# A change to a kernel

A Trainium2 kernel in Tile for eight cores. Each change is traced through the code before it is run; then its result is given, and at the end why.

## The inputs

From the reference program:

~~~python
kernel_name = 'mk_seq_preln_d1_jaxref_r4_7a8758'
~~~

The reference program's inputs, by name, type and shape, before any split over the cores:

~~~text
L0_attn_x_bld: bfloat16 [2, 2048, 256]
L0_attn_Wq: bfloat16 [256, 16, 64]
L0_attn_Wkv_down: bfloat16 [256, 64]
L0_attn_Wk_up: bfloat16 [64, 16, 64]
L0_attn_Wv_up: bfloat16 [64, 16, 64]
L0_attn_Wout: bfloat16 [16, 64, 256]
L0_ffn_router_W: bfloat16 [2, 256, 6]
L0_ffn_router_b: bfloat16 [2, 6]
L0_ffn_gate_bias: bfloat16 [2, 6]
L0_ffn_exp_Wup: bfloat16 [6, 256, 256]
L0_ffn_exp_bup: bfloat16 [6, 256]
L0_ffn_exp_Wg: bfloat16 [6, 256, 256]
L0_ffn_exp_bg: bfloat16 [6, 256]
L0_ffn_exp_Wdown: bfloat16 [6, 256, 256]
L0_ffn_exp_bdown: bfloat16 [6, 256]
L0_ffn_share_Wup: bfloat16 [256, 512]
L0_ffn_share_bup: bfloat16 [512]
L0_ffn_share_Wg: bfloat16 [256, 256]
L0_ffn_share_bg: bfloat16 [256]
L0_ffn_share_Wdown: bfloat16 [256, 256]
L0_ffn_share_bdown: bfloat16 [256]
L0_ffn_norm_w: bfloat16 [2, 256]
~~~

## The kernel

This version passes the check below.

~~~python
import concourse.bass as bass
from concourse import mybir
BF = mybir.dt.bfloat16
F = mybir.dt.float32
R = mybir.dt.float32r
H = mybir.dt.float16
AF = mybir.ActivationFunctionType
ALU = mybir.AluOpType
AX = mybir.AxisListType
GROUPS = [list(range(8))]
NE = 6
FIT = 128 * 64 - 0.5
ET = mybir.EngineType
def input_shard_spec():
    return {"L0_attn_x_bld": ("core_a", None, None)}
def kernel(tc, ins, outs):
    nc = tc.nc
    A = {k.replace("L0_attn_", "").replace("L0_ffn_", ""): v for k, v in ins.items()}
    out = outs[0]
    x = A["x_bld"]
    pid = nc.partition_id()
    jj = pid % 4
    with (
        tc.manual_schedule(engines={ET.PE, ET.Activation, ET.DVE, ET.Pool}),
        tc.sbuf_pool(name="w", bufs=1) as W,
        tc.sbuf_pool(name="wk", bufs=2) as wk,
        tc.sbuf_pool(name="sm", bufs=4) as sm,
        tc.psum_pool(name="ps_f", bufs=2) as ps_f,
    ):
        with (
            tc.sbuf_pool(name="ap", bufs=1) as AP,
            tc.sbuf_pool(name="pp", bufs=4) as ppool,
            tc.psum_pool(name="ps_s", bufs=2) as ps_s,
            tc.psum_pool(name="ps_o", bufs=2) as ps_o,
        ):
            xT = AP.tile([128, 2, 2048], BF, name="xT")
            xt = AP.tile([128, 16, 256], BF, name="xt")
            xtv = x.rearrange("b (k p) d -> b p k d", p=128)
            wqT = AP.tile([128, 8, 256], BF, name="wqT")
            wkv = AP.tile([128, 2, 64], BF, name="wkv")
            wku = AP.tile([64, 1024], BF, name="wku")
            xo = W.tile([128, 4, 256], BF, name="xo")
            xv = x.rearrange("b (t i f) d -> b i t f d", i=128, f=4)
            def load_rows(c):
                nc.sync.dma_start(out=xt[:, 4 * c:4 * c + 4, :], in_=xtv[0, :, 4 * c:4 * c + 4, :])
            def load_cols(c):
                nc.sync.dma_start_transpose(out=xT[:, :, 512 * c:512 * c + 512], in_=x[0, 512 * c:512 * c + 512, :])
            def load_wq(q):
                nc.sync.dma_start_transpose(out=wqT[:, 4 * q:4 * q + 4, :], in_=A["Wq"].rearrange("d h c -> d (h c)")[:, 512 * q:512 * q + 512])
            idf = W.tile([128, 128], F, name="idf")
            nc.gpsimd.memset(idf[:], 0.0)
            nc.gpsimd.affine_select(out=idf[:], in_=idf[:], compare_op=ALU.not_equal, fill=1.0, base=0, pattern=[[-1, 128]], channel_multiplier=1)
            nc.gpsimd.dma_start(out=xo[:], in_=xv[0, :, :, bass.ds(jj, 1), :].rearrange("i t f d -> i t (f d)"))
            nc.scalar.dma_start(out=xt[:, 0:4, :], in_=xtv[0, :, 0:4, :])
            nc.scalar.dma_start(out=wkv[:], in_=A["Wkv_down"].rearrange("(k p) c -> p k c", p=128))
            nc.scalar.dma_start(out=wku[:], in_=A["Wk_up"].rearrange("c h k -> c (h k)"))
            load_wq(0)
            load_cols(0)
            load_rows(1)
            load_cols(1)
            load_wq(1)
            wvu = AP.tile([64, 1024], BF, name="wvu")
            nc.sync.dma_start(out=wvu[:], in_=A["Wv_up"].rearrange("c h k -> c (h k)"))
            wo = AP.tile([128, 8, 256], BF, name="wo")
            nc.sync.dma_start(out=wo[:], in_=A["Wout"].rearrange("(m a) k o -> (a k) m o", a=2))
            for c in (2, 3):
                load_rows(c)
                load_cols(c)
            wgb = AP.tile([128, 14, 256], BF, name="wgb")
            nc.sync.dma_start(out=wgb[:, 12:14, :], in_=A["share_Wg"].rearrange("(k p) i -> p k i", p=128))
            wupT = AP.tile([128, 2, 1536], BF, name="wupT")
            supT = AP.tile([128, 4, 256], BF, name="supT")
            nc.sync.dma_start_transpose(out=supT[:], in_=A["share_Wup"][:, :])
            ewu = A["exp_Wup"].rearrange("e h i -> (e h) i")
            for c in range(3):
                nc.sync.dma_start(out=wgb[:, 4 * c:4 * c + 4, :], in_=A["exp_Wg"][2 * c:2 * c + 2, :, :].rearrange("e (k p) i -> p (e k) i", p=128))
                nc.sync.dma_start_transpose(out=wupT[:, :, 512 * c:512 * c + 512], in_=ewu[512 * c:512 * c + 512, :])
            rw = AP.tile([128, 2, 2, 6], BF, name="rw")
            nc.sync.dma_start(out=rw[:], in_=A["router_W"].rearrange("j (k p) e -> p j k e", p=128))
            bias_r = AP.tile([30, 128], BF, name="bias_r")
            nc.sync.dma_start(out=bias_r[0:12, :], in_=A["exp_bup"].rearrange("e (f p) -> (e f) p", p=128))
            nc.sync.dma_start(out=bias_r[12:24, :], in_=A["exp_bg"].rearrange("e (f p) -> (e f) p", p=128))
            nc.sync.dma_start(out=bias_r[24:28, :], in_=A["share_bup"].rearrange("(f p) -> f p", p=128))
            nc.sync.dma_start(out=bias_r[28:30, :], in_=A["share_bg"].rearrange("(f p) -> f p", p=128))
            bd = AP.tile([7, 256], BF, name="bd")
            nc.sync.dma_start(out=bd[0:6, :], in_=A["exp_bdown"][:, :])
            nc.sync.dma_start(out=bd[6:7, :], in_=A["share_bdown"].rearrange("(a o) -> a o", a=1))
            rb_b = W.tile([128, 12], BF, name="rb_b")
            nc.sync.dma_start(out=rb_b[:], in_=A["router_b"].rearrange("(a j) e -> a (j e)", a=1).to_broadcast([128, 12]))
            gb_b = W.tile([128, 12], BF, name="gb_b")
            nc.sync.dma_start(out=gb_b[:], in_=A["gate_bias"].rearrange("(a j) e -> a (j e)", a=1).to_broadcast([128, 12]))
            nw = W.tile([128, 512], BF, name="nw")
            nc.sync.dma_start(out=nw[:], in_=A["norm_w"].rearrange("(a j) e -> a (j e)", a=1).to_broadcast([128, 512]))
            wup = W.tile([128, 12, 256], R, name="wup")
            sup = W.tile([128, 2, 512], R, name="sup")
            wgm = W.tile([128, 16, 256], R, name="wgm")
            wd = W.tile([128, 14, 256], R, name="wd")
            def load_ffn(n):
                if n == 0:
                    nc.gpsimd.dma_start(out=sup[:], in_=A["share_Wup"].rearrange("(k p) i -> p k i", p=128))
                elif n == 4:
                    nc.gpsimd.dma_start(out=wd[:, 12:14, :], in_=A["share_Wdown"].rearrange("(k p) i -> p k i", p=128))
                else:
                    dst, nm, e0 = (wup, "exp_Wup", 2 * n - 2) if n < 4 else (wd, "exp_Wdown", 2 * n - 10)
                    nc.gpsimd.dma_start(out=dst[:, 2 * e0:2 * e0 + 4, :], in_=A[nm][e0:e0 + 2, :, :].rearrange("e (k p) i -> p (e k) i", p=128))
            idb = AP.tile([128, 128], BF, name="idb")
            mone = AP.tile([128, 1], F, name="mone")
            nc.vector.memset(mone[:], -1.0)
            ones1 = AP.tile([128, 1], F, name="ones1")
            nc.gpsimd.memset(ones1[:], 1.0)
            idh = W.tile([128, 128], H, name="idh")
            onesm = AP.tile([128, 128], BF, name="onesm")
            zz = AP.tile([128, 512], BF, name="zz")
            nc.vector.memset(zz[:], 0.0)
            nc.vector.memset(onesm[:], 1.0 / 256)
            mhalf = W.tile([128, 8], F, name="mhalf")
            nc.vector.memset(mhalf[:], -0.5)
            bk = AP.tile([128, 8, 128], BF, name="bk")
            nc.vector.memset(bk[:], 0.0)
            nc.vector.tensor_copy(idb[:], idf[:])
            nc.vector.tensor_copy(idh[:], idf[:])
            lat1 = AP.tile([128, 16, 66], H, name="lat1")
            nc.gpsimd.memset(lat1[:, :, 64:66], 1.0)
            tri = AP.tile([128, 32, 4], H, name="tri")
            nc.gpsimd.memset(tri[:], 1.0)
            nc.gpsimd.affine_select(out=tri[:].rearrange("p u f -> p (u f)"), in_=tri[:].rearrange("p u f -> p (u f)"), compare_op=ALU.is_ge, fill=0.0, base=0, pattern=[[1, 128]], channel_multiplier=-1)
            mask = AP.tile([128, 32], H, name="mask")
            nc.gpsimd.tensor_copy(mask[:], tri[:, :, bass.ds(jj, 1)].rearrange("p u f -> p (u f)"))
            pdiag = {}
            for r in (1, 2, 3):
                for k in range(2):
                    pdiag[r, k] = AP.tile([128, 2, 4, 128], H, name=f"pd{r}_{k}")
            bv = AP.tile([128, 8, 128], BF, name="bv")
            def clear(r):
                for k in range(2):
                    nc.gpsimd.memset(pdiag[r, k][:, :, :, 0:32 * r], 0.0)
            clear(1)
            clear(2)
            held_now = [False]
            ready = set()
            holding = {}
            def ff(shape, dt=F):
                held_now[0] = True
                return ps_f.tile(shape, dt, tag="ff", name="ff")
            live = []
            def advance(n=3):
                done = 0
                for g in list(live):
                    if done == n:
                        break
                    if not holding.get(id(g)) and sum(holding.values()) >= 2:
                        continue
                    held_now[0] = False
                    res = next(g, live)
                    done += res != "blocked"
                    if res is live:
                        live.remove(g)
                        holding.pop(id(g), None)
                    else:
                        holding[id(g)] = held_now[0]
            def until(*what):
                while not ready.issuperset(what):
                    advance()
            def need(*what):
                while not ready.issuperset(what):
                    yield "blocked"
            def flush():
                while live:
                    advance()
            def rsqrt(dst, src, mul, eps, n):
                ve = sm.tile([128, 4], F, tag="ve", name="ve")
                nc.vector.tensor_scalar(ve[:, 0:n], src, mul, eps, op0=ALU.mult, op1=ALU.add)
                nc.gpsimd.tensor_tensor(dst, ve[:, 0:n], mhalf[:, 0:n], op=ALU.pow)
            def stats(mv, src):
                st = sm.tile([128, 6], F, tag="st", name="st")
                nc.vector.bn_stats(st[:], src)
                nc.vector.bn_aggr(mv, st[:])
            qT = AP.tile([128, 4, 8, 128], H, name="qT")
            latT = AP.tile([128, 16, 128], H, name="latT")
            M = AP.tile([128, 2, 8, 128], H, name="M")
            wkc = AP.tile([128, 2, 2, 64], H, name="wkc")
            N = W.tile([128, 8, 256], H, name="N")
            mvo = sm.tile([128, 4, 2], F, tag="mvo", bufs=1, name="mvo")
            rso = sm.tile([128, 4], F, tag="rso", bufs=1, name="rso")
            early = [True]
            ffn = [False]
            def copy2(dst, src):
                (nc.scalar.copy if early[0] else nc.vector.tensor_copy)(dst, src)
            def keys(c, rs=None):
                if rs is None:
                    mv = sm.tile([128, 4, 2], F, tag="mvk", name="mv")
                    rs = sm.tile([128, 4], F, tag="rsk", name="rs")
                    for i in range(0, 4, 2):
                        st = [sm.tile([128, 6], F, tag="st", name="st") for _ in range(2)]
                        for k in range(2):
                            nc.vector.bn_stats(st[k][:], xt[:, 4 * c + i + k, :])
                        for k in range(2):
                            nc.vector.bn_aggr(mv[:, i + k, :], st[k][:])
                        if i == 0:
                            yield
                    rsqrt(rs[:], mv[:, :, 1], 1.0, 1e-5, 4)
                    rs = rs[:]
                    yield
                pl = ff([128, 4, 128])
                for i in range(4):
                    kt = 4 * c + i
                    for k in range(2):
                        nc.tensor.matmul(pl[:, i, :], xT[:, k, 128 * kt:128 * kt + 128], wkc[:, k, :, :].rearrange("p d c -> p (d c)"), start=(k == 0), stop=(k == 1))
                yield
                ld = wk.tile([128, 4, 128], H, tag="ld", name="ld")
                nc.vector.tensor_tensor(ld[:], pl[:], rs.unsqueeze(2).to_broadcast([128, 4, 128]), op=ALU.mult)
                nc.gpsimd.tensor_copy(lat1[:, 4 * c:4 * c + 4, 0:64], ld[:, :, 0:64])
                yield
                if not early[0]:
                    yield
                pt = ff([128, 4, 128], H)
                for i in range(4):
                    nc.tensor.transpose(pt[:, i, :], ld[:, i, :], idh[:])
                yield
                copy2(latT[:, 4 * c:4 * c + 4, :], pt[:])
                ready.add(("k", c))
            def q_block(t, mean=None, rstd=None):
                n = {0: 0, 1: 0, 2: 1, 3: 2}[t]
                if mean is None:
                    yield from need("own")
                mean = mvo[:, n, 0:1] if mean is None else mean
                rstd = rso[:, n:n + 1] if rstd is None else rstd
                xn = wk.tile([128, 256], H, tag="xn", name="xn")
                nc.vector.tensor_scalar(xn[:], xo[:, t, :], mean, rstd, op0=ALU.subtract, op1=ALU.mult)
                yield
                if not early[0]:
                    yield
                pt = ff([128, 2, 128], H)
                for k in range(2):
                    nc.tensor.transpose(pt[:, k, :], xn[:, 128 * k:128 * k + 128], idh[:])
                yield
                xnT = wk.tile([128, 2, 128], H, tag="xnT", name="xnT")
                copy2(xnT[:], pt[:])
                yield
                if not early[0]:
                    yield
                for q in range(2):
                    yield from need(("M", q))
                    pq = ff([128, 4, 128])
                    for m in range(4):
                        for k in range(2):
                            nc.tensor.matmul(pq[:, m, :], M[:, k, 4 * q + m, :], xnT[:, k, :], start=(k == 0), stop=(k == 1))
                    yield
                    nc.vector.tensor_copy(qT[:, t, 4 * q:4 * q + 4, :], pq[:])
                    if not early[0]:
                        yield
                    ready.add(("q", t, q))
            def prep_out():
                nc.gpsimd.memset(bv[:], 0.0)
                pv = ff([128, 8, 64], BF)
                for m in range(8):
                    nc.tensor.transpose(pv[:, m, :], wvu[:, 128 * m:128 * m + 128], idb[0:64, 0:64])
                yield
                nc.vector.tensor_copy(bv[0:64, :, 0:64], pv[0:64, :, :])
                nc.vector.tensor_copy(bv[64:128, :, 64:128], pv[64:128, :, :])
                yield
                yield
                for q in range(4):
                    pn = ff([128, 2, 256])
                    for m in range(2):
                        nc.tensor.matmul(pn[:, m, :], bv[:, 2 * q + m, :], wo[:, 2 * q + m, :], start=True, stop=True)
                    yield
                    nc.vector.tensor_copy(N[:, 2 * q:2 * q + 2, :], pn[:])
                    yield
                ready.add("N")
            rwf = W.tile([128, 2, 2, 6], F, name="rwf")
            biasb = AP.tile([128, 30], BF, name="biasb")
            bias = W.tile([128, 30], F, name="bias")
            bgm = W.tile([128, 8, 2], F, name="bgm")
            bdr = W.tile([7, 256], R, name="bdr")
            iota = W.tile([128, 8], F, name="iota")
            def gblk(u):
                return 2 * u if u < 6 else 12
            def bup_col(u):
                return 2 * u if u < 6 else 24 + 2 * (u - 6)
            def prep_ffn():
                nc.vector.tensor_copy(rwf[:], rw[:])
                nc.gpsimd.iota(iota[:], pattern=[[1, 8]], base=0, channel_multiplier=0, allow_small_or_imprecise_dtypes=True)
                pb = ff([128, 30], BF)
                nc.tensor.transpose(pb[:], bias_r[:], idb[0:30, 0:30])
                nc.vector.tensor_copy(bdr[:], bd[:])
                yield
                nc.vector.tensor_copy(biasb[:], pb[:])
                nc.vector.tensor_copy(bias[:], biasb[:])
                yield
                pm = ff([128, 8, 2])
                for u in range(8):
                    for f in range(2):
                        for k in range(2):
                            c = bup_col(u) + k
                            nc.tensor.matmul(pm[:, u, f:f + 1], wgb[:, gblk(u) + k, 128 * f:128 * f + 128], biasb[:, c:c + 1], start=(k == 0), stop=(k == 1))
                    if u == 3:
                        yield
                        held_now[0] = True
                yield
                nc.vector.tensor_tensor(bgm[:, 0:6, :], pm[:, 0:6, :], bias[:, 12:24].rearrange("p (u f) -> p u f", f=2), op=ALU.add)
                nc.vector.tensor_tensor(bgm[:, 6:8, :], pm[:, 6:8, :], bias[:, 28:30].unsqueeze(1).to_broadcast([128, 2, 2]), op=ALU.add)
                ready.add("f")
            def merge(units):
                for u in units:
                    pm = ff([128, 2, 256])
                    for hb in range(2):
                        for k in range(2):
                            lhs = wupT[:, k, 256 * u + 128 * hb:256 * u + 128 * hb + 128] if u < 6 else supT[:, 2 * (u - 6) + k, 128 * hb:128 * hb + 128]
                            nc.tensor.matmul(pm[:, hb, :], lhs, wgb[:, gblk(u) + k, :], start=(k == 0), stop=(k == 1))
                        yield
                        held_now[0] = hb == 0
                    (nc.scalar.copy if ffn[0] else nc.vector.tensor_copy)(wgm[:, 2 * u:2 * u + 2, :], pm[:])
                    yield
                if units[-1] == 3:
                    ready.add("m")
            x2 = W.tile([128, 4, 256], F, name="x2")
            xf = W.tile([128, 4, 256], F, name="xf")
            XF = W.tile([128, 2, 2, 256], F, name="XF")
            XR = W.tile([128, 2, 2, 256], R, name="XR")
            xTf = [XF[:, X] for X in range(2)]
            xTr = [XR[:, X] for X in range(2)]
            OT = [W.tile([128, 8, 128], H, name=f"OT{i}") for i in range(2)]
            def turn(t, key="x"):
                X, tb = divmod(t, 2)
                pt = ff([128, 2, 128])
                for k in range(2):
                    nc.tensor.transpose(pt[:, k, :], xf[:, t, 128 * k:128 * k + 128], idf[:])
                yield
                if ffn[0]:
                    nc.scalar.copy(xTr[X][:, :, 128 * tb:128 * tb + 128], pt[:])
                nc.vector.tensor_copy(xTf[X][:, :, 128 * tb:128 * tb + 128], pt[:])
                if not ffn[0]:
                    nc.gpsimd.tensor_copy(xTr[X][:, :, 128 * tb:128 * tb + 128], xTf[X][:, :, 128 * tb:128 * tb + 128])
                ready.add((key, t))
            steps = []
            for t in (1, 0, 2, 3):
                order = list(range(4 * t + 4))
                for g in range(2):
                    for n, kt in enumerate(order):
                        steps.append((t, g, kt, n == 0, n == len(order) - 1))
            S_of, P_of, O_of = {}, {}, {}
            def scores(i):
                t, g, kt, _, _ = steps[i]
                r = max(kt - 4 * t, 0)
                S = ps_s.tile([128, 2, 512], F, tag="S", name="S")
                for b in range(2):
                    nc.tensor.matmul(S[:, b, 0:4 * (128 - 32 * r)], latT[64 * b:64 * b + 64, kt, :], qT[64 * b:64 * b + 64, t, 4 * g:4 * g + 4, 32 * r:128], start=True, stop=True)
                S_of[i] = S
            def expo(i):
                t, g, kt, _, _ = steps[i]
                r = max(kt - 4 * t, 0)
                w = 128 - 32 * r
                S = S_of.pop(i)
                P = pdiag[r, g] if r else ppool.tile([128, 2, 4, 128], H, tag="P", name="P")
                nc.scalar.activation(P[:, :, :, 32 * r:128], S[:, :, 0:4 * w].rearrange("p b (i q) -> p b i q", q=w), AF.Exp, bias=mone[:])
                if kt >= 4 * t:
                    strip = P[:].rearrange("p b i q -> p (b i) q")[:, :, 32 * r:32 * r + 32]
                    (nc.gpsimd if r < 2 else nc.vector).tensor_tensor(strip, strip, mask[:].unsqueeze(1).to_broadcast([128, 8, 32]), op=ALU.mult)
                P_of[i] = P
            def values(i):
                t, g, kt, first, last = steps[i]
                P = P_of.pop(i)
                for b in range(2):
                    if first:
                        O_of[b] = ps_o.tile([128, 4, 65], F, tag="O", name="O")
                    O = O_of[b]
                    for h in range(4):
                        nc.tensor.matmul(O[:, h, :], P[:, b, h, :], lat1[:, kt, 0:65], start=(first and h == 0), stop=last, skip_group_check=True)
            On_of = {}
            def epilogue(t, g, check=None):
                On_of[t, g] = On = wk.tile([128, 4, 2, 64], H, tag="On", name="On")
                rd = [RD[:, t, 8 * g + 4 * b:8 * g + 4 * b + 4] for b in range(2)]
                if check:
                    for b in range(2):
                        nc.vector.reciprocal(rd[b], O_of[b][:, :, 64])
                    next(check)
                for b in range(2):
                    O = O_of[b]
                    if not check:
                        nc.vector.reciprocal(rd[b], O[:, :, 64])
                    nc.vector.tensor_tensor(On[:, :, b, :], O[:, :, 0:64], rd[b].unsqueeze(2).to_broadcast([128, 4, 64]), op=ALU.mult)
                    if check:
                        next(check, None)
                yield
                if not ffn[0]:
                    yield
                pt = ff([128, 4, 128], H)
                for i in range(4):
                    nc.tensor.transpose(pt[:, i, :], On[:, i, :, :].rearrange("p b c -> p (b c)"), idh[:])
                yield
                nc.vector.tensor_copy(OT[t % 2][:, 4 * g:4 * g + 4, :], pt[:])
                if g == 0:
                    return
                yield
                if not ffn[0]:
                    yield
                yield from need("N")
                pj = ff([128, 256])
                for m in range(8):
                    nc.tensor.matmul(pj[:], OT[t % 2][:, m, :], N[:, m, :], start=(m == 0), stop=(m == 7))
                    if m == 3:
                        yield
                        held_now[0] = True
                yield
                nc.vector.tensor_tensor(x2[:, t, :], pj[:], xo[:, t, :], op=ALU.add)
                mv = sm.tile([128, 2], F, tag="mvf", name="mv")
                rs = sm.tile([128, 1], F, tag="rsf", name="rs")
                stats(mv[:], x2[:, t, :])
                rsqrt(rs[:], mv[:, 1:2], 1.0, 1e-5, 1)
                yield
                yield
                nc.vector.tensor_scalar(xf[:, t, :], x2[:, t, :], mv[:, 0:1], rs[:, 0:1], op0=ALU.subtract, op1=ALU.mult)
                yield
                yield from turn(t)
            RD = W.tile([128, 4, 16], F, name="RD")
            cap = W.tile([128, 4], F, name="cap")
            safe = W.tile([1, 1], mybir.dt.int32, name="safe")
            def caps():
                jv = sm.tile([128, 4], F, tag="jv", bufs=1, name="jv")
                nc.gpsimd.iota(jv[:], pattern=[[1, 4]], base=0, channel_multiplier=0, allow_small_or_imprecise_dtypes=True)
                n1 = sm.tile([128, 4], F, tag="n1", bufs=1, name="n1")
                nc.gpsimd.iota(n1[:], pattern=[[512, 4]], base=0, channel_multiplier=4, allow_small_or_imprecise_dtypes=True)
                jc = sm.tile([128, 1], F, tag="jc", bufs=1, name="jc")
                nc.gpsimd.tensor_copy(jc[:], jv[:, bass.ds(jj, 1)])
                yield
                yield
                nc.vector.tensor_scalar(n1[:], n1[:], jc[:], 1.0 / 128, op0=ALU.add, op1=ALU.add)
                nc.vector.reciprocal(cap[:], n1[:])
                nc.vector.tensor_scalar(cap[:], cap[:], 64.0, None, op0=ALU.mult)
            def check_rows():
                low = sm.tile([128, 4, 16], F, tag="low", bufs=1, name="low")
                nc.vector.tensor_tensor(low[:], RD[:], cap[:].unsqueeze(2).to_broadcast([128, 4, 16]), op=ALU.is_le)
                fit = sm.tile([128, 4, 16], F, tag="fit", bufs=1, name="fit")
                nc.vector.scalar_tensor_tensor(fit[:], RD[:], 1.0 / 46000, low[:], op0=ALU.is_ge, op1=ALU.mult)
                cnt = sm.tile([128, 1], F, tag="cnt", bufs=1, name="cnt")
                nc.vector.tensor_reduce(cnt[:], fit[:].rearrange("p a b -> p (a b)"), axis=AX.X, op=ALU.add)
                yield
                pc = ff([1, 2])
                nc.tensor.matmul(pc[:, 0:1], cnt[:], ones1[:], start=True, stop=True)
                nc.vector.tensor_scalar(safe[:], pc[:, 0:1], FIT, None, op0=ALU.is_ge)
            def exact_attention(pending):
                with tc.sbuf_pool(name="ex", bufs=1) as ex:
                    jv = ex.tile([128, 4], F, name="jv")
                    nc.gpsimd.iota(jv[:], pattern=[[1, 4]], base=0, channel_multiplier=0, allow_small_or_imprecise_dtypes=True)
                    thr = ex.tile([128, 1], F, name="thr")
                    nc.gpsimd.tensor_copy(thr[:], jv[:, bass.ds(jj, 1)])
                    Sm = ex.tile([128, 2048], F, name="Sm")
                    nc.gpsimd.iota(Sm[:], pattern=[[1, 2048]], base=0, channel_multiplier=-4, allow_small_or_imprecise_dtypes=True)
                    kq = ex.tile([128, 2048], H, name="kq")
                    nc.vector.tensor_copy(kq[:], Sm[:])
                    neg = ex.tile([128, 512], BF, name="neg")
                    P = xt[:, :, 0:128].bitcast(H)
                    PT = xt[:, :, 128:256].bitcast(H)
                    Oe = ex.tile([128, 8, 2, 64], H, name="Oe")
                    with tc.For_i(0, 2) as X:
                        with tc.For_i(0, 2) as tb:
                            t = X * 2 + tb
                            with tc.For_i(0, 8) as m:
                                qs = ex.tile([128, 128], H, name="qs")
                                nc.vector.tensor_copy(qs[:], qT[:].rearrange("p t m q -> p (t m) q")[:, bass.ds(t * 8 + m, 1), :].rearrange("p a q -> p (a q)"))
                                for b in range(2):
                                    rows = slice(64 * b, 64 * b + 64)
                                    for hf in range(2):
                                        S = ps_s.tile([128, 2, 512], F, tag="S", name="S")
                                        for c in range(2):
                                            k0 = 8 * hf + 4 * c
                                            nc.tensor.matmul(S[:, c, :], qs[rows, :], latT[rows, k0:k0 + 4, :], start=True, stop=True)
                                        for c in range(2):
                                            at = slice(1024 * hf + 512 * c, 1024 * hf + 512 * c + 512)
                                            nc.vector.tensor_scalar(neg[:], kq[:, at], thr[:], -1.0e30, op0=ALU.is_gt, op1=ALU.mult)
                                            nc.vector.tensor_tensor(Sm[:, at], S[:, c, :], neg[:], op=ALU.add)
                                    mx = sm.tile([128, 1], F, tag="emx", name="mx")
                                    nc.vector.tensor_reduce(mx[:], Sm[:], axis=AX.X, op=ALU.max, negate=True)
                                    den = sm.tile([128, 1], F, tag="eden", name="den")
                                    nc.scalar.activation(P, Sm[:].rearrange("p (k q) -> p k q", q=128), AF.Exp, bias=mx[:], accum_out=den[:])
                                    for hf in range(2):
                                        pt = ff([128, 8, 128], H)
                                        for i in range(8):
                                            nc.tensor.transpose(pt[:, i, :], P[:, 8 * hf + i, :], idh[:])
                                        nc.vector.tensor_copy(PT[:, 8 * hf:8 * hf + 8, :], pt[:])
                                    O = ps_o.tile([128, 4, 65], F, tag="O", name="O")
                                    for kt in range(16):
                                        nc.tensor.matmul(O[:, 0, 0:64], PT[:, kt, :], lat1[:, kt, 0:64], start=(kt == 0), stop=(kt == 15))
                                    rd = sm.tile([128, 1], F, tag="erd", name="rd")
                                    nc.vector.reciprocal(rd[:], den[:])
                                    nc.vector.tensor_scalar(Oe[:, bass.ds(m, 1), b, :].rearrange("p a c -> p (a c)"), O[:, 0, 0:64], rd[:], None, op0=ALU.mult)
                            nc.vector.tensor_scalar(thr[:], thr[:], 512.0, None, op0=ALU.add)
                            for g in range(2):
                                pt = ff([128, 4, 128], H)
                                for i in range(4):
                                    nc.tensor.transpose(pt[:, i, :], Oe[:, 4 * g + i, :, :].rearrange("p b c -> p (b c)"), idh[:])
                                nc.vector.tensor_copy(OT[1][:, 4 * g:4 * g + 4, :], pt[:])
                            pj = ff([128, 256])
                            for m in range(8):
                                nc.tensor.matmul(pj[:], OT[1][:, m, :], N[:, m, :], start=(m == 0), stop=(m == 7))
                            xe = ex.tile([128, 256], F, name="xe")
                            nc.vector.tensor_tensor(xe[:], pj[:], xo[:, bass.ds(t, 1), :].rearrange("p a d -> p (a d)"), op=ALU.add)
                            nc.vector.tensor_copy(x2[:, bass.ds(t, 1), :].rearrange("p a d -> p (a d)"), xe[:])
                            mv = sm.tile([128, 2], F, tag="mvf", name="mv")
                            rs = sm.tile([128, 1], F, tag="rsf", name="rs")
                            stats(mv[:], xe[:])
                            rsqrt(rs[:], mv[:, 1:2], 1.0, 1e-5, 1)
                            nc.vector.tensor_scalar(xe[:], xe[:], mv[:, 0:1], rs[:, 0:1], op0=ALU.subtract, op1=ALU.mult)
                            nc.vector.tensor_copy(xf[:, bass.ds(t, 1), :].rearrange("p a d -> p (a d)"), xe[:])
                            pt = ff([128, 2, 128])
                            for k in range(2):
                                nc.tensor.transpose(pt[:, k, :], xe[:, 128 * k:128 * k + 128], idf[:])
                            for k in range(2):
                                at = bass.ds(X * 512 + tb * 128 + 256 * k, 128)
                                nc.vector.tensor_copy(XF[:].rearrange("p x k q -> p (x k q)")[:, at], pt[:, k, :])
                                nc.vector.tensor_copy(XR[:].rearrange("p x k q -> p (x k q)")[:, at], pt[:, k, :])
                    nc.vector.tensor_copy(pending[:], Oe[:, 4:8])
            w_of = {}
            def gates(j, X):
                if j == 0:
                    yield from need("f", ("x", 2 * X), ("x", 2 * X + 1))
                pg = ff([128, 2, 6])
                for tb in range(2):
                    for k in range(2):
                        nc.tensor.matmul(pg[:, tb, :], xTf[X][:, k, 128 * tb:128 * tb + 128], rwf[:, j, k, :], start=(k == 0), stop=(k == 1))
                yield
                gt = sm.tile([128, 2, 6], F, tag="gt", name="gt")
                nc.vector.tensor_tensor(gt[:], pg[:], rb_b[:, 6 * j:6 * j + 6].unsqueeze(1).to_broadcast([128, 2, 6]), op=ALU.add)
                bi = sm.tile([128, 2, 8], F, tag="bi", name="bi")
                nc.vector.memset(bi[:], -3.0e38)
                nc.vector.tensor_tensor(bi[:, :, 0:6], gt[:], gb_b[:, 6 * j:6 * j + 6].unsqueeze(1).to_broadcast([128, 2, 6]), op=ALU.add)
                mx = sm.tile([128, 2, 8], F, tag="mx", name="mx")
                ix = sm.tile([128, 2, 8], mybir.dt.uint32, tag="ix", name="ix")
                for tb in range(2):
                    nc.vector.max(mx[:, tb, :], bi[:, tb, :])
                    nc.vector.max_index(ix[:, tb, :], mx[:, tb, :], bi[:, tb, :])
                yield
                yield
                ixf = sm.tile([128, 2, 2], F, tag="ixf", name="ixf")
                nc.vector.tensor_copy(ixf[:], ix[:, :, 0:2])
                sel = sm.tile([128, 2, 2, 6], F, tag="sel", name="sel")
                nc.vector.tensor_tensor(sel[:], iota[:, 0:6].unsqueeze(1).unsqueeze(1).to_broadcast([128, 2, 2, 6]), ixf[:].unsqueeze(3).to_broadcast([128, 2, 2, 6]), op=ALU.is_equal)
                on = sm.tile([128, 2, 6], F, tag="on", name="on")
                nc.vector.tensor_tensor(on[:], sel[:, :, 0, :], sel[:, :, 1, :], op=ALU.add)
                sg = sm.tile([128, 2, 6], F, tag="sg", name="sg")
                nc.vector.tensor_tensor(sg[:], gt[:], on[:], op=ALU.mult)
                G = sm.tile([128, 2], F, tag="G", name="G")
                nc.vector.tensor_reduce(G[:], sg[:], axis=AX.X, op=ALU.add)
                df = sm.tile([128, 2, 6], F, tag="df", name="df")
                nc.vector.scalar_tensor_tensor(df[:], G[:].unsqueeze(2).to_broadcast([128, 2, 6]), -0.5, gt[:], op0=ALU.mult, op1=ALU.add)
                yield
                yield
                th = sm.tile([128, 2, 6], F, tag="th", name="th")
                nc.scalar.activation(th[:], df[:], AF.Tanh)
                yield
                yield
                nc.vector.tensor_scalar(th[:], th[:], 0.5, 0.5, op0=ALU.mult, op1=ALU.add)
                w8 = sm.tile([128, 2, 8], F, tag="w8", name="w8")
                nc.vector.memset(w8[:, :, 6:8], 2.0)
                nc.vector.tensor_tensor(w8[:, :, 0:6], th[:], on[:], op=ALU.mult)
                yield
                yield
                yield
                pw = ff([8, 256])
                for tb in range(2):
                    nc.tensor.transpose(pw[:, 128 * tb:128 * tb + 128], w8[:, tb, :], idf[:])
                yield
                wT = sm.tile([8, 256], R, tag="wT", name="wT")
                nc.vector.tensor_copy(wT[:], pw[:])
                wb = wk.tile([128, 6, 256], F, tag="wb", name="wb")
                for e in range(6):
                    nc.sync.dma_start(out=wb[:, e, :], in_=wT[e:e + 1, :].bitcast(F).unsqueeze(1).to_broadcast([1, 128, 256]))
                w_of[j, X] = (wT, wb)
            def run(*gens):
                gens = list(gens)
                while gens:
                    for g in list(gens):
                        if next(g, gens) is gens:
                            gens.remove(g)
            def merge_q(q):
                for k in range(2):
                    pm = ff([128, 4, 128])
                    for m in range(4):
                        nc.tensor.matmul(pm[:, m, :], wqT[:, 4 * q + m, 128 * k:128 * k + 128], bk[:, 4 * q + m, :], start=True, stop=True)
                    yield
                    if k and early[0]:
                        nc.scalar.mul(M[:, k, 4 * q:4 * q + 4, :], pm[:], 0.125)
                    else:
                        nc.vector.tensor_scalar(M[:, k, 4 * q:4 * q + 4, :], pm[:], 0.125, None, op0=ALU.mult)
                ready.add(("M", q))
            warm_ps = ps_s.tile([128, 2, 512], F, tag="S", name="S")
            def warm(n):
                for _ in range(n):
                    nc.tensor.matmul(warm_ps[:, 0, :], zz[:, 0:128], zz[:], start=True, stop=True)
            def many(mv, srcs):
                sts = [sm.tile([128, 6], F, tag="st0", bufs=8, name="st") for _ in srcs]
                for st, src in zip(sts, srcs):
                    nc.vector.bn_stats(st[:], src)
                for i, st in enumerate(sts):
                    nc.vector.bn_aggr(mv[:, i, :], st[:])
            def moments(n, name):
                return (sm.tile([128, n, 2], F, tag="mv" + name, bufs=1, name="mv"), sm.tile([128, n], F, tag="rs" + name, bufs=1, name="rs"))
            mvk, rsk = moments(4, "k0")
            mvo1, rso1 = moments(1, "o1")
            mvk1, rsk1 = moments(4, "k1")
            nc.tensor.addr_align(256, offset=216)
            warm(8)
            many(mvk, [xt[:, i, :] for i in range(4)])
            rsqrt(rsk[:], mvk[:, :, 1], 1.0, 1e-5, 4)
            cm = ff([128, 64])
            for k in range(2):
                nc.tensor.matmul(cm[:], onesm[:], wkv[:, k, :], start=(k == 0), stop=(k == 1))
            pk = ff([128, 8, 64], BF)
            for m in range(8):
                nc.tensor.transpose(pk[:, m, :], wku[:, 128 * m:128 * m + 128], idb[0:64, 0:64])
            warm(2)
            nc.vector.tensor_tensor(wkc[:], wkv[:].unsqueeze(2).to_broadcast([128, 2, 2, 64]), cm[:].unsqueeze(1).unsqueeze(1).to_broadcast([128, 2, 2, 64]), op=ALU.subtract)
            nc.vector.tensor_copy(bk[0:64, :, 0:64], pk[0:64, :, :])
            nc.scalar.copy(bk[64:128, :, 64:128], pk[64:128, :, :])
            many(mvo1, [xo[:, 1, :]])
            rsqrt(rso1[:], mvo1[:, :, 1], 1.0, 1e-5, 1)
            clear(3)
            mg = merge_q(0)
            kg = keys(0, rsk[:])
            qg = q_block(1, mvo1[:, 0, 0:1], rso1[:])
            next(kg)
            next(mg)
            next(qg)
            next(mg)
            next(kg)
            next(qg)
            next(mg, None)
            many(mvk1, [xt[:, 4 + i, :] for i in range(4)])
            rsqrt(rsk1[:], mvk1[:, :, 1], 1.0, 1e-5, 4)
            next(qg)
            next(kg)
            next(qg)
            run(kg)
            next(qg, None)
            early[0] = False
            live.append(qg)
            holding[id(qg)] = False
            mg1 = merge_q(1)
            kg1 = keys(1, rsk1[:])
            live.insert(0, kg1)
            live.append(mg1)
            def own_stats():
                for n, t in enumerate((0, 2, 3)):
                    stats(mvo[:, n, :], xo[:, t, :])
                    yield
                rsqrt(rso[:, 0:3], mvo[:, 0:3, 1], 1.0, 1e-5, 3)
                ready.add("own")
            starts = {1: [own_stats], 4: [lambda: q_block(0)], 6: [prep_out], 12: [lambda: q_block(2)], 16: [lambda: keys(2)],
                      24: [prep_ffn], 30: [lambda: merge([6, 7, 0, 1, 2, 3])], 32: [lambda: q_block(3)], 34: [lambda: keys(3)], 50: [caps]}
            def close(i):
                g = epilogue(*steps[i][0:2])
                next(g)
                return g
            MERGE = 30
            scores(0)
            for i, (t, g, kt, first, last) in enumerate(steps):
                expo(i)
                if i + 1 < len(steps):
                    until(("k", steps[i + 1][2] // 4), ("q", *steps[i + 1][0:2]))
                    scores(i + 1)
                if i > 1:
                    values(i - 2)
                for f in starts.get(i, []):
                    live.insert(len(live) if i == MERGE else max(len(live) - 1, 0) if i > MERGE and "m" not in ready else len(live), f())
                g = None
                if i > 1 and steps[i - 2][4]:
                    g = close(i - 2)
                advance()
                if g is not None:
                    live.insert(0, g)
                if 4 <= i and i % 4 == 0 and i // 4 <= 8:
                    load_ffn(i // 4 - 1)
            values(len(steps) - 2)
            values(len(steps) - 1)
            flush()
            ffn[0] = True
            for _ in merge([4]):
                pass
            last_block = epilogue(3, 1, check_rows())
            next(last_block)
            for _ in merge([5]):
                pass
            live.append(last_block)
            is_safe = nc.values_load(safe[0:1, 0:1], engines=[ET.PE, ET.Activation, ET.DVE, ET.Pool, ET.SP], min_val=0, max_val=1, skip_runtime_bounds_check_because="a comparison wrote it")
            with tc.If(is_safe == 0, preferred_fallthrough_block=False):
                exact_attention(On_of[3, 1])
        with (
            tc.sbuf_pool(name="wf", bufs=2, reuse_waits="tile") as wf,
            tc.psum_pool(name="ps_h", bufs=4, reuse_waits="tile") as ps_h,
            tc.psum_pool(name="ps_g", bufs=2, reuse_waits="tile") as ps_g,
        ):
            aw_of = {0: [], 1: []}
            def new_aw():
                return wf.tile([128, 2, 256], R, tag="aw", bufs=14, name="aw")
            ffn[0] = True
            pending = []
            def unit(j, X, u, post):
                gp = ps_g.tile([128, 2, 256], F, tag="g", name="gp")
                hp = ps_h.tile([128, 2, 256], F, tag="h", name="hp")
                for f in range(2):
                    for k in range(2):
                        nc.tensor.matmul(gp[:, f, :], wgm[:, 2 * u + k, 128 * f:128 * f + 128], xTr[X][:, k, :], start=(k == 0), stop=(k == 1))
                advance()
                for f in range(2):
                    for k in range(2):
                        up = wup[:, 2 * u + k, 128 * f:128 * f + 128] if u < 6 else sup[:, k, 256 * (u - 6) + 128 * f:256 * (u - 6) + 128 * f + 128]
                        nc.tensor.matmul(hp[:, f, :], up, xTr[X][:, k, :], start=(k == 0), stop=(k == 1))
                advance()
                s = wf.tile([128, 2, 256], F, tag="s", bufs=3, name="s")
                for f in range(2):
                    nc.scalar.activation(s[:, f, :], gp[:, f, :], AF.Silu, bias=bgm[:, u, f:f + 1])
                settle()
                def act():
                    a = wf.tile([128, 2, 256], F, tag="a", bufs=8, name="a")
                    bu = bup_col(u)
                    for f in range(2):
                        nc.vector.scalar_tensor_tensor(a[:, f, :], hp[:, f, :], bias[:, bu + f:bu + f + 1], s[:, f, :], op0=ALU.add, op1=ALU.mult)
                    post(a)
                pending.append(act)
            def settle():
                while pending:
                    pending.pop(0)()
            def up(j, X):
                aws = aw_of[X] = []
                held = []
                def weigh():
                    while held and (j, X) in w_of:
                        e, a = held.pop(0)
                        aw = new_aw()
                        nc.gpsimd.tensor_tensor(aw[:], a[:], w_of[j, X][1][:, e, :].unsqueeze(1).to_broadcast([128, 2, 256]), op=ALU.mult)
                        aws.append(aw)
                def shared(a):
                    held.append(a)
                    if len(held) == 2:
                        aw = new_aw()
                        nc.gpsimd.tensor_tensor(aw[:], held.pop()[:], held.pop()[:], op=ALU.add)
                        aws.append(aw)
                def routed(e, a):
                    held.append((e, a))
                    weigh()
                for u in [6, 7, 0, 1, 2, 3, 4, 5]:
                    unit(j, X, u, shared if u > 5 else lambda a, u=u: routed(u, a))
                    yield
                pending.append(weigh)
            def down(j, X, tb):
                wT = w_of[j, X][0]
                t = 2 * X + tb
                c = slice(128 * tb, 128 * tb + 128)
                pd = ps_h.tile([128, 256], F, tag="h", name="pd")
                nc.tensor.matmul(pd[:], wT[0:7, c], bdr[:], start=True, stop=False)
                for n, u in enumerate([6, 0, 1, 2, 3, 4, 5]):
                    if n == 3:
                        advance()
                    for f in range(2):
                        nc.tensor.matmul(pd[:], aw_of[X][n][:, f, c], wd[:, 2 * u + f, :], start=False, stop=(n == 6 and f == 1))
                advance()
                y = wf.tile([128, 256], F, tag="y", name="y")
                nc.vector.tensor_tensor(y[:], pd[:], xf[:, t, :], op=ALU.add)
                sq = wf.tile([128, 256], F, tag="sq", name="sq")
                ss = sm.tile([128, 1], F, tag="ss", name="ss")
                nc.scalar.activation(sq[:], y[:], AF.Square, accum_out=ss[:])
                rs = sm.tile([128, 1], F, tag="rms", name="rs")
                if j:
                    yn = wf.tile([128, 256], F, tag="yn", name="yn")
                    nc.vector.tensor_tensor(yn[:], y[:], nw[:, 256:512], op=ALU.mult)
                    rsqrt(rs[:], ss[:], 1.0 / 256, 1e-6, 1)
                    yo = wf.tile([128, 256], BF, tag="yo", bufs=4, name="yo")
                    nc.vector.scalar_tensor_tensor(yo[:], yn[:], rs[:], x2[:, t, :], op0=ALU.mult, op1=ALU.add)
                    return yo
                rsqrt(rs[:], ss[:], 1.0 / 256, 1e-6, 1)
                nc.vector.scalar_tensor_tensor(xf[:, t, :], y[:], rs[:], nw[:, 0:256], op0=ALU.mult, op1=ALU.mult)
                advance()
            def later(n, gen):
                for _ in range(n):
                    yield
                yield from gen
            def both(X):
                yield from need(("y", 2 * X), ("y", 2 * X + 1))
                yield from gates(1, X)
            until("m", "f", ("x", 0), ("x", 1))
            live.insert(0, gates(0, 0))
            live.append(gates(0, 1))
            for _ in up(0, 0):
                pass
            until(("x", 2), ("x", 3))
            for _ in up(0, 1):
                pass
            settle()
            flush()
            settle()
            for t in range(4):
                down(0, t // 2, t % 2)
                live.append(later(3, turn(t, "y")))
                if t == 1:
                    live.append(both(0))
            live.append(both(1))
            until(("y", 0), ("y", 1))
            for _ in up(1, 0):
                pass
            until(("y", 2), ("y", 3))
            every = wf.tile([128, 4, 8, 256], BF, name="every", bufs=1)
            with tc.collective(replica_groups=GROUPS, shared_outs=[every[:, t] for t in range(4)], sems=4) as cc:
                for _ in up(1, 1):
                    pass
                settle()
                flush()
                settle()
                ov = out.rearrange("b (t i j) d -> t i b j d", i=128, j=4)
                for t in range(4):
                    yo = down(1, t // 2, t % 2)
                    cc.remote_dma_broadcast_einops(every[:, t], yo[:], remote_sem=cc.sems[t], repeat="R p f -> S p R f")
                for t in range(4):
                    cc.wait_inc(cc.sems[t], 16, acquire=[every[:, t]])
                    for b in range(2):
                        nc.sync.dma_start(out=ov[t, :, b], in_=every[:, t, 4 * b:4 * b + 4, :])
~~~

## The check

Each version is built for the chip and then run in the instruction-level simulator with its race detector on. The run must end, and the outputs must be finite and agree with the reference within bounds. A version can fail by a data race, a semaphore race, a deadlock, NaN or inf, wrong values, a read of memory that it has not written, or a refusal by the build. The simulator fills memory that was never written with NaN and refuses most reads of bytes that still belong to an earlier tile. Tile gives a tile its slot at its first write; tiles of one tag take their slots in the order in which the code first writes them, while other ready work may be reordered; a deadlock over slots is found when the kernel is built. The race detector takes semaphore waits and drains, with what follows from them, as order. Queue order serves between TensorE's matmuls and transposes, except in the row-tile case below; on another engine it does not order a compute instruction's write after an earlier compute instruction's read, whatever the distance. It also counts as data races, when nothing orders them, two engines on one PSUM bank and 32-partition quadrant, reads included; two matmuls from different row tiles of one tiling mode into one bank and quadrant; and two Pool instructions in which different Q7 cores both read or both write the same 16 partitions, the cores being counted from each operand's start partition. A wait on an engine's compute instruction covers its earlier compute instructions. Most reads of SBUF or PSUM bytes last written under another tensor's name are refused, padding included.

## Change 1, to the kernel above

~~~diff
--- before.py
+++ after.py
@@ -272,7 +272,7 @@
             biasb = AP.tile([128, 30], BF, name="biasb")
             bias = W.tile([128, 30], F, name="bias")
             bgm = W.tile([128, 8, 2], F, name="bgm")
-            bdr = W.tile([7, 256], R, name="bdr")
+            bdr = [W.tile([7, 256], R, name="bdr0"), W.tile([7, 256], H, name="bdr1")]
             iota = W.tile([128, 8], F, name="iota")
             def gblk(u):
                 return 2 * u if u < 6 else 12
@@ -283,7 +283,8 @@
                 nc.gpsimd.iota(iota[:], pattern=[[1, 8]], base=0, channel_multiplier=0, allow_small_or_imprecise_dtypes=True)
                 pb = ff([128, 30], BF)
                 nc.tensor.transpose(pb[:], bias_r[:], idb[0:30, 0:30])
-                nc.vector.tensor_copy(bdr[:], bd[:])
+                nc.vector.tensor_copy(bdr[0][:], bd[:])
+                nc.vector.tensor_copy(bdr[1][:], bd[:])
                 yield
                 nc.vector.tensor_copy(biasb[:], pb[:])
                 nc.vector.tensor_copy(bias[:], biasb[:])
@@ -512,7 +513,7 @@
                                 nc.vector.tensor_copy(XR[:].rearrange("p x k q -> p (x k q)")[:, at], pt[:, k, :])
                     nc.vector.tensor_copy(pending[:], Oe[:, 4:8])
             w_of = {}
-            def gates(j, X):
+            def gates(j, X, again=False):
                 if j == 0:
                     yield from need("f", ("x", 2 * X), ("x", 2 * X + 1))
                 pg = ff([128, 2, 6])
@@ -561,11 +562,14 @@
                 for tb in range(2):
                     nc.tensor.transpose(pw[:, 128 * tb:128 * tb + 128], w8[:, tb, :], idf[:])
                 yield
-                wT = sm.tile([8, 256], R, tag="wT", name="wT")
+                if again:
+                    wT, wb = w_of[j, X]
+                else:
+                    wT = sm.tile([8, 256], H if j else R, tag=f"wT{j}", bufs=2, name="wT")
+                    wb = (wf if j else wk).tile([128, 6, 256], H if j else F, tag=f"wb{j}", name="wb")
                 nc.vector.tensor_copy(wT[:], pw[:])
-                wb = wk.tile([128, 6, 256], F, tag="wb", name="wb")
                 for e in range(6):
-                    nc.sync.dma_start(out=wb[:, e, :], in_=wT[e:e + 1, :].bitcast(F).unsqueeze(1).to_broadcast([1, 128, 256]))
+                    nc.sync.dma_start(out=wb[:, e, :], in_=(wT[e:e + 1, :] if j else wT[e:e + 1, :].bitcast(F)).unsqueeze(1).to_broadcast([1, 128, 256]))
                 w_of[j, X] = (wT, wb)
             def run(*gens):
                 gens = list(gens)
@@ -647,7 +651,7 @@
                 rsqrt(rso[:, 0:3], mvo[:, 0:3, 1], 1.0, 1e-5, 3)
                 ready.add("own")
             starts = {1: [own_stats], 4: [lambda: q_block(0)], 6: [prep_out], 12: [lambda: q_block(2)], 16: [lambda: keys(2)],
-                      24: [prep_ffn], 30: [lambda: merge([6, 7, 0, 1, 2, 3])], 32: [lambda: q_block(3)], 34: [lambda: keys(3)], 50: [caps]}
+                      24: [prep_ffn], 30: [lambda: merge([6, 7, 0, 1, 2, 3])], 32: [lambda: q_block(3)], 34: [lambda: keys(3)], 46: [caps], 50: [lambda: gates(0, 0)]}
             def close(i):
                 g = epilogue(*steps[i][0:2])
                 next(g)
@@ -685,6 +689,8 @@
             is_safe = nc.values_load(safe[0:1, 0:1], engines=[ET.PE, ET.Activation, ET.DVE, ET.Pool, ET.SP], min_val=0, max_val=1, skip_runtime_bounds_check_because="a comparison wrote it")
             with tc.If(is_safe == 0, preferred_fallthrough_block=False):
                 exact_attention(On_of[3, 1])
+                for _ in gates(0, 0, True):
+                    pass
         with (
             tc.sbuf_pool(name="wf", bufs=2, reuse_waits="tile") as wf,
             tc.psum_pool(name="ps_h", bufs=4, reuse_waits="tile") as ps_h,
@@ -728,7 +734,7 @@
                     while held and (j, X) in w_of:
                         e, a = held.pop(0)
                         aw = new_aw()
-                        nc.gpsimd.tensor_tensor(aw[:], a[:], w_of[j, X][1][:, e, :].unsqueeze(1).to_broadcast([128, 2, 256]), op=ALU.mult)
+                        (nc.vector if (j, X) == (1, 1) and e > 3 else nc.gpsimd).tensor_tensor(aw[:], a[:], w_of[j, X][1][:, e, :].unsqueeze(1).to_broadcast([128, 2, 256]), op=ALU.mult)
                         aws.append(aw)
                 def shared(a):
                     held.append(a)
@@ -748,7 +754,7 @@
                 t = 2 * X + tb
                 c = slice(128 * tb, 128 * tb + 128)
                 pd = ps_h.tile([128, 256], F, tag="h", name="pd")
-                nc.tensor.matmul(pd[:], wT[0:7, c], bdr[:], start=True, stop=False)
+                nc.tensor.matmul(pd[:], wT[0:7, c], bdr[j][:], start=True, stop=False)
                 for n, u in enumerate([6, 0, 1, 2, 3, 4, 5]):
                     if n == 3:
                         advance()
@@ -779,7 +785,6 @@
                 yield from need(("y", 2 * X), ("y", 2 * X + 1))
                 yield from gates(1, X)
             until("m", "f", ("x", 0), ("x", 1))
-            live.insert(0, gates(0, 0))
             live.append(gates(0, 1))
             for _ in up(0, 0):
                 pass
~~~

### Trace

1. Hunks in order.
 - `bdr` becomes a list: `bdr0` [7,256] R and `bdr1` [7,256] H, both in `W`.
 - `prep_ffn` fills both from `bd` on VectorE.
 - `gates` gains `again`.
 - `wT` becomes tags `wT0` (R) and `wT1` (H), two slots each in `sm`. `wb` becomes `wb0` (F, in `wk`) and `wb1` (H, in `wf`). With `again`, the tiles in `w_of` are rewritten.
 - `starts` moves `caps` from 50 to 46 and starts `gates(0, 0)` at 50.
 - The `If` body gains `gates(0, 0, True)`.
 - `weigh` puts e = 4, 5 of (1,1) on VectorE.
 - `down` uses `bdr[j]`.
 - The late `live.insert(0, gates(0, 0))` goes.

2. New names. `bdr[0]` and `bdr[1]` are both written in `prep_ffn` before its first `yield`, from `bd`, whose seven rows come from two DMAs. `down` reads all seven rows. `wf` in `(wf if j else wk)` is bound only by the second `with`, but the conditional reads it only for j = 1, and `gates(1, X)` is created in `both`, after that `with` opens. No name is read unbound.

3. Space during attention, in bytes per partition with 32-byte padding.
 - `W`: 3648 (xo, idf, rb_b, gb_b, nw) + 47104 (wup, sup, wgm, wd) + 288 + 4096 (N) + 288 + 1536 (both bdr) + 32 + 16384 (x2, xf, XF, XR) + 4096 (OT) + 320 = 77792.
 - `wk`: (1024+512+512+1024+6144)·2 = 18432.
 - `sm`: four-slot tags 1088·4 = 4352, single and st0 tags 1152, wT0 2048, wT1 1024, total 8576.
 - `ap`: 82496. `pp`: 8192. `ex`: 8192+4096+2048+1024+1024+256+64 = 16704.
 - Sum: 212192. The Trainium skill's SBUF page gives about 208 KiB usable, so about 600 bytes remain. The old form had bdr 512 less and wT 1024 more, hence 212704. The change shrinks this phase.

4. Space in the second phase. `wf`: aw 28672, s 6144, a 16384, y/sq/yn 6144, yo 2048, every 16384, wb1 6144 = 81920. With 104800 outside, that is 186720, far below the limit.

5. When does `gates(0, 0)` run? The steps are t = 1 (0 to 15), t = 0 (16 to 23), t = 2 (24 to 47), t = 3 (48 to 79). It first needs "f", ("x",0), ("x",1). The t = 0 epilogue opens at i = 25, so x0 and x1 come long before 50; otherwise `need` yields "blocked". `rwf`, `iota` and `bias` come from `prep_ffn`, which adds "f" at its end. `rb_b`, `gb_b` and `idf` are in `W` and loaded early. `flush()` after step 79 runs the generator out, so `w_of[0, 0]` exists before the `If`.

6. Can the two `ff` slots lock up? `gates` holds one `ff` from `pg` to the `gt` line and one from `pw` to the wT copy, each over one yield. `advance` refuses a non-holder when `sum(holding.values()) >= 2`, and a holder's next step reads its bank before asking for another. `epilogue` and `merge` set `held_now[0]` where they keep a bank across extra yields. So a third `ff` is never written ahead of the reader that frees a slot on the same in-order engines. PSUM in this phase is 2 + 4 + 2 = 8 banks, unchanged.

7. The Tanh now falls between Exps on ScalarE. The Trainium skill's ScalarE page lists tanh in `exp_and_others`, and the back end places loads where needed. Values are unaffected.

8. The `If` body. On the taken path `exact_attention` rewrites XF for X = 0, then `gates(0, 0, True)` passes `need` at once and recomputes. `nc.vector.tensor_copy(wT[:], pw[:])` rewrites a tile that earlier broadcasts read, and the six DMAs rewrite `wb`. Both tiles are live because `down(0, 0, …)` and `weigh` read them later, so the dependency tracker sees ordinary WAR and WAW accesses. The DMAs are issued from SP; `engines=[…, ET.SP]` in `values_load` gives SP the condition. Does `last_block` hold an `ff` here? With `check`, `pc` is written and read into `safe` within the second `next(check, None)`, before the first yield, so none is held. On the untaken path, the first weights stand and were computed from the accepted XF.

9. Is anything stale on the safe path? The early weights read XF written by `turn(0)` and `turn(1)`. Before the `If`, only `turn(2)` also writes XF, in X = 1. `xf` for t = 0, 1 stays until `down(0, …)`. Nothing is stale.

10. The removed insert. `until("m", "f", …)` finds everything ready. `live` is then [last_block, gates(0,1)]. `last_block` needs about ten turns and up(0,0) gives sixteen, so gates(0,1) starts there or soon after. It needs about a dozen yields, within the sixteen of up(0,1), so the final `weigh` finds `w_of[0, 1]`. Less competition only makes this earlier. Up(0,0) finds `w_of[0, 0]` at once and fills `aws` in the order shared, 0 to 5, as `down` indexes it.

11. fp16 operands. `wT[0:7, c]` and `bdr[1]` are both H, with 7 contraction rows from partition 0 on both. The remaining matmuls of the group are R into the same fp32 bank; only the first has `start=True`, so the sum continues. The `wb1` broadcast is H to H, so no cast is asked of an SP DMA, which the Trainium skill's DMA page reserves for GpSimd. For j = 0 the `bitcast(F)` remains. Weights lie in 0 to 1 or equal 2.0, so rounding is near 5e-4 relative, about bf16 output error or below.

12. The VectorE multiply for (1,1), e = 4, 5: `a` F, `wb1` H, output `aw` R, all in SBUF from partition 0, so no quadrant mismatch. VectorE already writes R in `XR` and `wT`. The `aw` slots: 14, seven per `up`; those for (1,1) reuse (0,1)'s, whose readers in `down(0, 1, …)` precede on TensorE. Pool's e = 3 depends only on work written earlier in the code, so first-write order across the two engines makes no cycle. `down(1, 1, …)` reads them after tracked waits.

13. `wb1` takes space freed by `ap`, `pp` or `ex`. `wf` has `reuse_waits="tile"`, and the two slots serve (1,0) and (1,1), one each. Each `wb[:, e, :]` is written before its multiply; all six come before `w_of` is set.

14. `caps` at 46: `cap` is written during attention and, outside `caps` itself, read only in `check_rows`, after `flush()`. The bufs=1 tags are used once.

15. Weighing: no hunk leaves an unordered access, unwritten bytes, a slot cycle or an illegal operand. The riskiest new access is the rewriting of live `wT` by VectorE and of live `wb` by SP DMAs inside the `If`; `wT, wb = w_of[j, X]` keeps the same tracked tiles, and the SP entry in `values_load` closes it. How the builder balances DMA semaphores on the untaken branch is not printed; this is the remaining doubt. The forecast is a pass.

Verdict before the run: it passes the check (chance of passing: 80 in 100).

### Result

The version passed the check.

## Why change 1 passed

A near version deadlocked:

~~~text
concourse.bass_interp.DeadlockException: Deadlock detected!
Tile bdr_232 (needed by I-934, InstTensorCopy from kernel.py::287) is waiting for a slot of tag 'bdr' (without tag= or offset=, a tile's tag is its name) of pool 'w' (bufs=1); all of that tag's slots are held by bdr_231.
If the tiles on a line above must be live at the same time, raise bufs= for their tag or give some of them another tag.
Core 0, ins I-950, InstTensorCopy from kernel.py::289 deadlocked waiting for instruction I-934, InstTensorCopy from kernel.py::287 to start in instruction I-950
[cut]
~~~

From that version to this one:

~~~diff
--- before.py
+++ after.py
@@ -273,5 +273,5 @@
             bias = W.tile([128, 30], F, name="bias")
             bgm = W.tile([128, 8, 2], F, name="bgm")
-            bdr = [W.tile([7, 256], d, name="bdr") for d in (R, H)]
+            bdr = [W.tile([7, 256], R, name="bdr0"), W.tile([7, 256], H, name="bdr1")]
             iota = W.tile([128, 8], F, name="iota")
             def gblk(u):
~~~

The change needs two copies of `bd` live together: `bdr[0]` for `down(0, ...)` and `bdr[1]` for `down(1, ...)`. Both are first written back to back in `prep_ffn`, and the matmuls that read them come only in the last phase. Pool `W` has `bufs=1`, and a tile without `tag=` or `offset=` takes its name as tag, as the message says. So the names decide whether the two get one slot or two.

This version writes `bdr = [W.tile([7, 256], R, name="bdr0"), W.tile([7, 256], H, name="bdr1")]`: two tags, one slot each, and no wait.

The near version used `name="bdr"` for both. At its first write the second tile, `bdr_232`, needed the slot that `bdr_231` held until `down(0, ...)` had read it. VectorE's I-934, the second `tensor_copy`, therefore could not start, and the later copy I-950 on the same engine stood behind it. The matmuls in `down(0, ...)` that would free the slot come later in the program and also read `wT[0:7, c]`, which VectorE writes after I-934 with `nc.vector.tensor_copy(wT[:], pw[:])`, so the wait closes on itself. Tile found this at build, so no program reached a chip.

The other paired names keep apart too: `wT` and `wb` carry `tag=f"wT{j}"` and `tag=f"wb{j}"`, and the two `X` of each `j` fill two slots.

The trace in hindsight. The forecast was right. The trace reached a pass without testing the slot of `bdr`. Step 2 settles only who writes and reads the pair, and step 3 counts "both bdr" as two allocations without naming the rule that distinct names give distinct tags. Step 15's "no hunk leaves ... a slot cycle" thus rests on nothing shown for that pair.

Step 13 holds: `W`, `wk` and `sm` stay open, and `wf` at 81920 bytes is smaller than the 82496 of the closed `ap` alone. Step 8 has a slip: `pc` and `safe` are written in the first `next(check, None)`, which is the second call on `check` after the plain `next(check)`. It is still before the first `yield` of `epilogue`, so the conclusion that no `ff` is held stands.

The run settles the doubt about the untaken branch only for the simulator.

To carry over. When one tile becomes two that must be live together in a pool with `bufs=1`, check that their names or tags differ, or raise `bufs=` for their tag, since the tag of a tile without `tag=` or `offset=` is its name and the second first write otherwise waits on the first tile's last reader.
